# A change to a kernel

A Trainium2 kernel in raw Bass. Each change is traced through the code before it is run; then its result is given, and at the end why.

## The inputs

From the reference program:

~~~python
kernel_name = 'mk_dlrm_tower_d1_rec_r8_6da897'
~~~

The reference program's inputs, by name, type and shape:

~~~text
dense_ctx: float32 [2048, 16]
ids: int32 [2048, 39]
tbl_0: float32 [125000, 16]
tbl_1: float32 [125000, 16]
tbl_2: float32 [1250, 16]
tbl_3: float32 [125000, 16]
tbl_4: float32 [1000, 16]
tbl_5: float32 [1250, 16]
tbl_6: float32 [12500, 16]
tbl_7: float32 [1000, 16]
tbl_8: float32 [1000, 16]
tbl_9: float32 [125000, 16]
tbl_10: float32 [1250, 16]
tbl_11: float32 [1250, 16]
tbl_12: float32 [12500, 16]
tbl_13: float32 [1000, 16]
tbl_14: float32 [12500, 16]
tbl_15: float32 [1000, 16]
tbl_16: float32 [125000, 16]
tbl_17: float32 [125000, 16]
tbl_18: float32 [12500, 16]
tbl_19: float32 [12500, 16]
tbl_20: float32 [125000, 16]
tbl_21: float32 [1000, 16]
tbl_22: float32 [12500, 16]
tbl_23: float32 [12500, 16]
tbl_24: float32 [125000, 16]
tbl_25: float32 [12500, 16]
tbl_26: float32 [12500, 16]
tbl_27: float32 [12500, 16]
tbl_28: float32 [1250, 16]
tbl_29: float32 [12500, 16]
tbl_30: float32 [1000, 16]
tbl_31: float32 [1250, 16]
tbl_32: float32 [12500, 16]
tbl_33: float32 [1250, 16]
tbl_34: float32 [1000, 16]
tbl_35: float32 [12500, 16]
tbl_36: float32 [1000, 16]
tbl_37: float32 [1000, 16]
tbl_38: float32 [125000, 16]
W_top1: float32 [272, 512]
b_top1: float32 [512]
W_top2: float32 [512, 256]
b_top2: float32 [256]
W_top3: float32 [256, 1]
L0_rec_w0: float32 [39, 39, 128]
L0_rec_w1: float32 [39, 64, 128]
L0_rec_w2: float32 [39, 64, 128]
L0_rec_b0: float32 [128]
L0_rec_b1: float32 [128]
L0_rec_b2: float32 [128]
~~~

## The kernel

This version passes the check below.

~~~python
from contextlib import ExitStack
import concourse.bass as bass
from concourse import mybir
P = 128
B = 2048
F = 39
D = 16
S = 128
HALF = S // 2
BT = B // P
LANES = 4
Q = D // LANES
CHUNK = LANES * P
CHUNKS = BT * Q
ROT = 3
ROWS0 = ROT * F
ROTATIONS = list(range((F + 1) // 2))
T0 = -(-len(ROTATIONS) // ROT)
ROWS = F + ROT * T0
T1 = (F + 1) // 2
I0 = (T0 + 1) // 2
TILES0 = [tuple(range(2 * j, min(2 * j + 2, T0))) for j in range(I0)]
I1 = T1 // 2
PRODS = 8
HIS = 6
LOS = 4
SPREAD_PLACE = 5
TRANSPOSE_PLACE = 17
STACK_PLACE = 18
ROT_PLACE = 21
DIRECT1_PLACE = 0
RELU2_PLACE = 3
MAPS1_PLACE = 5
DIRECT0_PLACE = 6
GATHER_PLACE = 2
SUM_PLACE = 7
QUARTERS = [range(F * i // 4, F * (i + 1) // 4) for i in range(4)]
LAG = 4
H1 = 512
H2 = 256
DENSE = 16
M1 = H1 // P
M2 = H2 // P
NB = 512
BLOCKS = B // NB
ALU = mybir.AluOpType
ACT = mybir.ActivationFunctionType
F32 = mybir.dt.float32
I32 = mybir.dt.int32
F32R = mybir.dt.float32r
WHOLE, V, G = "whole", "V", "G"
KINDS1 = [V, G, WHOLE, G, V, G, WHOLE, G, V, WHOLE]
KINDS2 = [V, G, WHOLE, G, V, WHOLE, G, G, V, G]
MID = "TT0T000"
HEAD2 = I1 - MID.count("T")
LAYER1 = [(1, j, kind) for j, kind in enumerate(KINDS1)]
LAYER0 = [(0, j, WHOLE) for j in range(I0)]
LAYER2 = [(2, j, kind) for j, kind in enumerate(KINDS2)]
HEAD, TAIL = LAYER2[:HEAD2], LAYER2[HEAD2:]
MIDDLE = [(TAIL if x == "T" else LAYER0)[MID[:i].count(x)] for i, x in enumerate(MID)]
ITEMS = LAYER1 + MIDDLE + HEAD
FIRST_ITEMS = LAYER1 + LAYER0 + HEAD
LAST_ITEMS = LAYER1 + TAIL + HEAD + TAIL
TWICE = len(TAIL)
def count(items, kinds):
    return sum(kind in kinds for _, _, kind in items)
NI = len(ITEMS)
NS = count(ITEMS, (V, G))
STORED = (WHOLE, G)
NP = count(ITEMS, STORED)
WHOLE1, WHOLE2 = ([j for _, j, kind in layer if kind == WHOLE] for layer in (LAYER1, LAYER2))
SPLIT1, SPLIT2 = ([j for _, j, kind in layer if kind != WHOLE] for layer in (LAYER1, LAYER2))
ALL = (WHOLE, V, G)
assert Q % 2 == 0 and NP * Q % PRODS == 0 and NS * Q % HIS == 0 and NS * Q % LOS == 0 and len(TAIL) == 3
assert 2 * H1 <= len(SPLIT1) * 2 * S and M1 * H2 <= len(SPLIT2) * 2 * S
def wait_past(eng, sem, value):
    if not isinstance(value, int) or value > 0:
        eng.wait_ge(sem, value)
def before(c, kinds=ALL):
    start = count(LAYER0, kinds)
    if isinstance(c, int) and c == 0:
        return start
    return start + count(FIRST_ITEMS, kinds) + count(ITEMS, kinds) * (c - 1)
def items_of(c):
    if isinstance(c, int):
        return LAYER0 if c < 0 else FIRST_ITEMS if c == 0 else LAST_ITEMS if c == CHUNKS - 1 else ITEMS
    return ITEMS
def upto(c, k, kinds=ALL):
    own = count(items_of(c)[:k + 1], kinds)
    return own if isinstance(c, int) and c < 0 else before(c, kinds) + own
def at(c, layer, j, late=False):
    where = [k for k, item in enumerate(items_of(c)) if item[:2] == (layer, j)]
    return where[-1 if late else 0]
def place(items, k):
    return k - len(TAIL) if items is FIRST_ITEMS else k
def back(c, k, n, kinds=ALL):
    while True:
        for i in range(k - 1, -1, -1):
            n -= items_of(c)[i][2] in kinds
            if n == 0:
                return c, i
        if isinstance(c, int) and c < 0:
            return None
        c, k = c - 1, len(items_of(c - 1))
def dlrm_tower(nc, tables, ids, dense_t, ident, w0a, w0b, w1_whole, w2_whole, w_split, cin_bias, wt1, bt1,
               wt2, bt2, wt3, x0rows, logits, out):
    with ExitStack() as ctx:
        def sb(name, shape, dt=F32):
            return ctx.enter_context(nc.sbuf_tensor(name, shape, dt))
        def ps(name, shape, dt=F32):
            return ctx.enter_context(nc.psum_tensor(name, shape, dt))
        def sem(name):
            return ctx.enter_context(nc.semaphore(name))
        ident_sb = sb("ident_sb", [P, P])
        w0_sb = sb("w0_sb", [P, T0, S])
        w1_sb = sb("w1_sb", [P, 2 * len(WHOLE1), S])
        w2_sb = sb("w2_sb", [P, 2 * len(WHOLE2), S])
        w_hi = sb("w_hi", [P, NS, 2, S], F32R)
        w_lo = sb("w_lo", [P, NS, 2, S], F32R)
        cb_sb = sb("cb_sb", [P, 3])
        wt3_sb = sb("wt3_sb", [P, M2])
        bt1_sb = sb("bt1_sb", [P, M1])
        bt2_sb = sb("bt2_sb", [P, M2])
        ids_sb = sb("ids_sb", [P, F], I32)
        emb = sb("emb", [P, F, D])
        emb_rot = sb("emb_rot", [P, D, ROWS0])
        x0stack = sb("x0stack", [ROWS0, CHUNK])
        x0rot = sb("x0rot", [P, T0, CHUNK])
        x0rep = sb("x0rep", [P, TWICE + I1, 2, CHUNK])
        prod = sb("prod", [P, PRODS, 2, CHUNK])
        hi = sb("hi", [P, HIS, 2, CHUNK], F32R)
        lo = sb("lo", [P, LOS, 2, CHUNK], F32R)
        direct = sb("direct", [P, 2, 2, CHUNK])
        lanesum = sb("lanesum", [P, 2, CHUNK // 2])
        logit = sb("logit", [P, 2, P])
        ps_v = ps("ps_v", [P, 2, CHUNK])
        maps1 = ps("maps1", [P, CHUNK])
        maps2 = ps("maps2", [P, CHUNK])
        ps_z0 = ps("ps_z0", [P, CHUNK])
        ps_z1 = ps("ps_z1", [P, CHUNK])
        ps_z2 = ps("ps_z2", [P, CHUNK])
        ps_x = ps("ps_x", [P, CHUNK])
        stage0 = prod[:, 0:2, :, :].rearrange("p a b n -> p (a b n)")[:, 0:2 * T0 * S] \
            .rearrange("p (a g m) -> p a g m", a=2, m=S)
        stage = x0rep[:, 0:5, :, :].rearrange("p a b n -> p (a b n)")[:, 0:NS * 2 * S] \
            .rearrange("p (k g m) -> p k g m", g=2, m=S)
        once = x0rep[:, I1 - TWICE:I1, :, :].rearrange("p a b n -> p (a b n)")
        dense_sb = once[0:DENSE, 0:B]
        wt1_sb = once[:, B:B + 2 * H1].rearrange("p (k m) -> p k m", k=2)
        wt2_sb = x0rot[:, 0:2, :].rearrange("p a n -> p (a n)").rearrange("p (k m) -> p k m", k=M1)
        wt1d_sb = x0rot[0:DENSE, 2, 0:H1]
        all_logits = x0rep[:, 3:I1 - TWICE, :, :].rearrange("p a b n -> p (a b n)") \
            .rearrange("p (k n) -> p k n", k=2)
        hidden = x0rep[:, 0:3, :, :].rearrange("p a b n -> p (a b) n")
        y_sb = direct[0:1, :, :, :].rearrange("p a b n -> p (a b n)")
        w1_hi, w1_lo = (w[:, 0:2 * H1 // (2 * S), :, :].rearrange("p k g m -> p (k g m)")
                        .rearrange("p (k m) -> p k m", k=2) for w in (w_hi, w_lo))
        w2_hi, w2_lo = (w[:, NS - M1 * H2 // (2 * S):, :, :].rearrange("p k g m -> p (k g m)")
                        .rearrange("p (k m) -> p k m", k=M1) for w in (w_hi, w_lo))
        logit_hi, logit_lo = hi[:, 0, :, :], lo[:, 0, :, :]
        hidden_hi, hidden_lo = (x[:, 2:4, :, :].rearrange("p a b n -> p (a b) n") for x in (hi, lo))
        ps_h1 = (ps_v[:, 0, :], ps_v[:, 1, :], maps1[:, :], maps2[:, :])
        s_ids = [sem(f"s_ids{i}") for i in range(4)]
        s_cin_w = sem("s_cin_w")
        s_mlp_c = sem("s_mlp_c")
        s_mlp_w = sem("s_mlp_w")
        s_spill = sem("s_spill")
        s_reload = sem("s_reload")
        s_store = sem("s_store")
        s_rot_start = sem("s_rot_start")
        s_rot = sem("s_rot")
        s_rep = [sem(f"s_rep{j}") for j in range(I1)]
        s_gather = [sem(f"s_gather{i}") for i in range(4)]
        s_w0 = sem("s_w0")
        s_whi = sem("s_whi")
        s_wlo = sem("s_wlo")
        s_spread = sem("s_spread")
        s_xt = sem("s_xt")
        s_stack = sem("s_stack")
        s_prod = sem("s_prod")
        s_hi = sem("s_hi")
        s_lov = sem("s_lov")
        s_log = sem("s_log")
        s_used = sem("s_used")
        s_maps1 = sem("s_maps1")
        s_maps2 = sem("s_maps2")
        s_direct0 = sem("s_direct0")
        s_direct1 = sem("s_direct1")
        s_direct2 = sem("s_direct2")
        s_add = sem("s_add")
        s_sum = sem("s_sum")
        s_h1 = sem("s_h1")
        s_h1r = sem("s_h1r")
        s_h1_lo = sem("s_h1_lo")
        s_mlp_hi = sem("s_mlp_hi")
        s_mlp_lo = sem("s_mlp_lo")
        s_logit_hi = sem("s_logit_hi")
        s_logit_lo = sem("s_logit_lo")
        s_h2 = sem("s_h2")
        s_h2r = sem("s_h2r")
        s_y = sem("s_y")
        s_yc = sem("s_yc")
        s_out = sem("s_out")
        CIN_LOADS = 7
        ADDS = 2 * Q
        block = ctx.enter_context(nc.Block())
        def pair(parity, j):
            return x0rep[:, j + (TWICE if parity and j >= HEAD2 else 0), :, :]
        def wait_lo(eng, c, k):
            kind = items_of(c)[k][2]
            eng.wait_ge(s_lov if kind == V else s_log, upto(c, k, (kind,)))
        def wait_split_free(eng, c, k, buffers):
            past = back(c, k, buffers, (V, G))
            if past:
                eng.wait_ge(s_used, upto(*past))
        def slot_of(q, c, k, kinds, buffers):
            own = count(items_of(c)[:k], kinds)
            if isinstance(c, int) and c < 0:
                return own
            return (before(c if isinstance(c, int) and c == 0 else Q + q, kinds) + own) % buffers
        def split_slot(q, c, k, buffers):
            return slot_of(q, c, k, (V, G), buffers)
        def product_of(q, c, k):
            if items_of(c)[k][2] == V:
                return ps_v[:, :, :]
            return prod[:, slot_of(q, c, k, STORED, PRODS), :, :]
        def make_lo(eng, op, c, q, k, done):
            eng.wait_ge(s_hi, upto(c, k, (V, G)))
            wait_split_free(eng, c, k, LOS)
            op(lo[:, split_slot(q, c, k, LOS), :, :], product_of(q, c, k),
               hi[:, split_slot(q, c, k, HIS), :, :].bitcast(F32),
               ALU.subtract).then_inc(done, 1)
        def store_rows(eng, n, parity):
            eng.wait_ge(s_stack, n + 1)
            eng.nop(nofuse=True)
            if not isinstance(n, int) or n > 1:
                eng.wait_ge(s_prod, upto(n - 2, I1 - 1))
                eng.nop(nofuse=True)
            for at_row, rows in ((0, F), (F, ROWS - F)):
                eng.dma_start(x0rows[parity, at_row:at_row + rows, :], x0stack[0:rows, :]).then_inc(s_store, 16)
        def rotations(eng, n, parity):
            eng.wait_ge(s_store, 32 * (n + 1))
            eng.nop(nofuse=True)
            if not isinstance(n, int) or n > 0:
                c = n - 2
                eng.wait_ge(s_prod, upto(c, at(c, 0, I0 - 1)))
                eng.nop(nofuse=True)
            start = isinstance(n, int) and n == 0
            groups = ((0, 2, s_rot_start), (2, T0 - 2, s_rot)) if start else ((0, T0, s_rot),)
            for first, tiles, landed in groups:
                for i in range(ROT):
                    rows = x0rows[parity, T0 * i + first:T0 * i + first + 1, :]
                    rows = bass.AP(rows.tensor, rows.offset, [[CHUNK, F], [1, tiles * CHUNK]])
                    eng.dma_start(x0rot[F * i:F * (i + 1), first:first + tiles, :].rearrange("p a n -> p (a n)"),
                                  rows).then_inc(landed, 16)
        @block.sync
        def _(sp):
            def replicate(n, parity):
                c = n - 1
                for j in list(range(HEAD2, I1)) + list(range(HEAD2)):
                    if (not isinstance(n, int) or n > 0) and (2, j) in [x[:2] for x in items_of(c)]:
                        sp.wait_ge(s_prod, upto(c, at(c, 2, j)))
                        sp.nop(nofuse=True)
                    for i in range(2):
                        rows = x0rows[parity, 4 * j + 2 * i:4 * j + 2 * i + 1, :]
                        rows = bass.AP(rows.tensor, rows.offset, [[0, HALF], [1, 2 * CHUNK]])
                        sp.dma_start(pair(parity, j)[HALF * i:HALF * (i + 1), :, :].rearrange("p b n -> p (b n)"),
                                     rows).then_inc(s_rep[j], 16)
            def spill(t):
                sp.wait_ge(s_add, ADDS * (t + 1))
                sp.nop(nofuse=True)
                sp.dma_start(logits[:, :, bass.ds(P * t, P)], logit[:, :, :]).then_inc(s_spill, 16)
            def load_ids(t, i):
                first, fields = QUARTERS[i][0], len(QUARTERS[i])
                if not isinstance(t, int) or t > 0:
                    sp.wait_ge(s_gather[i], 16 * fields * t)
                    sp.nop(nofuse=True)
                sp.dma_start(ids_sb[:, first:first + fields],
                             ids[bass.ds(t, 1), :, first:first + fields].rearrange("o p f -> (o p) f")) \
                    .then_inc(s_ids[i], 16)
            def step(t, q):
                c = Q * t + q
                replicate(c + 1, (q + 1) % 2)
            for i in range(4):
                load_ids(0, i)
            for dst, src in ((stage, w_split.rearrange("p (k g) m -> p k g m", g=2)),
                             (stage0[:, 0, :, :], w0a), (stage0[:, 1, :, :], w0b),
                             (ident_sb[:, :], ident), (w1_sb[:, :, :], w1_whole),
                             (w2_sb[:, :, :], w2_whole), (cb_sb[:, :], cin_bias)):
                sp.dma_start(dst, src).then_inc(s_cin_w, 16)
            for dst, src in ((wt3_sb[:, :], wt3), (bt1_sb[:, :], bt1), (bt2_sb[:, :], bt2)):
                sp.dma_start(dst, src).then_inc(s_mlp_c, 16)
            for i in range(4):
                load_ids(1, i)
            sp.wait_ge(s_wlo, 1)
            store_rows(sp, 0, 0)
            rotations(sp, 0, 0)
            replicate(0, 0)
            store_rows(sp, 1, 1)
            rotations(sp, 1, 1)
            step(0, 0)
            load_ids(2, 0)
            load_ids(2, 1)
            step(0, 1)
            load_ids(2, 2)
            with sp.Fori(0, BT - 2) as t:
                step(t, 2)
                load_ids(t + 2, 3)
                step(t, 3)
                load_ids(t + 3, 0)
                step(t + 1, 0)
                load_ids(t + 3, 1)
                spill(t)
                step(t + 1, 1)
                load_ids(t + 3, 2)
            for q in range(2, Q):
                step(BT - 2, q)
            step(BT - 1, 0)
            spill(BT - 2)
            for q in range(1, Q - 1):
                step(BT - 1, q)
            end = CHUNKS - 1
            sp.wait_ge(s_prod, upto(end, at(end, 2, I1 - 1)))
            sp.dma_start(dense_sb, dense_t).then_inc(s_mlp_w, 16)
            sp.dma_start(wt1_sb, wt1[0:2 * P, :].rearrange("(k p) m -> p k m", p=P)).then_inc(s_mlp_w, 16)
            sp.dma_start(wt1d_sb, wt1[2 * P:, :]).then_inc(s_mlp_w, 16)
            sp.dma_start(wt2_sb, wt2.rearrange("(k p) m -> p k m", p=P)).then_inc(s_mlp_w, 16)
            sp.wait_ge(s_spill, 16 * (BT - 1))
            sp.wait_ge(s_prod, upto(end, at(end, 2, HEAD2 - 1)))
            sp.dma_start(all_logits[:, :, 0:P * (BT - 1)], logits[:, :, 0:P * (BT - 1)]).then_inc(s_reload, 16)
            sp.wait_ge(s_yc, BLOCKS)
            sp.dma_start(out.rearrange("b o -> o b"), y_sb).then_inc(s_out, 16)
            sp.wait_ge(s_out, 16)
        @block.gpsimd
        def _(pool):
            def gather(i, fields):
                for f in fields:
                    pool.indirect_dma_start(
                        emb[:, f, :], None, tables[f][:, :],
                        bass.IndirectOffsetOnAxis(ap=ids_sb[:, f:f + 1], axis=0)).then_inc(s_gather[i], 16)
            def lane_sums(t, q):
                c, half = Q * t + q, CHUNK // 2
                r = direct[:, q % 2, :, :]
                pool.wait_ge(s_direct0, c + 1)
                pool.wait_ge(s_direct1, c + 1)
                pool.wait_ge(s_direct2, c + 1)
                done = ADDS * t + (2 * q - 1 if q else 0)
                wait_past(pool, s_add, done)
                if q == 0:
                    pool.tensor_tensor(lanesum[:, :, :], r[:, :, 0:half], r[:, :, half:], ALU.add) \
                        .then_inc(s_add, 1)
                    pool.wait_ge(s_add, done + 1)
                else:
                    pool.tensor_tensor(lanesum[:, :, :], lanesum[:, :, :], r[:, :, 0:half], ALU.add) \
                        .then_inc(s_add, 1)
                    pool.wait_ge(s_add, done + 1)
                    pool.tensor_tensor(lanesum[:, :, :], lanesum[:, :, :], r[:, :, half:], ALU.add) \
                        .then_inc(s_add, 1)
                    pool.wait_ge(s_add, done + 2)
                pool.sem_inc(s_sum, 1)
                if q == Q - 1:
                    last = isinstance(t, int) and t == BT - 1
                    if last:
                        pool.wait_ge(s_prod, upto(c, at(c, 2, HEAD2 - 1)))
                    else:
                        wait_past(pool, s_spill, 16 * t)
                    pool.tensor_tensor(all_logits[:, :, P * t:] if last else logit[:, :, :],
                                       lanesum[:, :, 0:P], lanesum[:, :, P:half], ALU.add).then_inc(s_add, 1)
            def step(t, q, tile=None, i=None):
                c = Q * t + q
                items = items_of(c)
                mine = [k for k, (_, _, kind) in enumerate(items) if kind == G]
                start, summed = GATHER_PLACE if q == 2 else 0, SUM_PLACE
                fields = list(QUARTERS[i]) if tile is not None else []
                for n, k in enumerate(mine):
                    if n == summed and (not isinstance(c, int) or c > 0):
                        lane_sums(*((t, q - 1) if q else (t - 1, Q - 1)))
                    if n == start and fields:
                        pool.wait_ge(s_ids[i], 16 * (tile + 1))
                        pool.nop(nofuse=True)
                        pool.wait_ge(s_spread, ROT * tile)
                        pool.nop(nofuse=True)
                    make_lo(pool, pool.tensor_tensor, c, q, k, s_log)
                    if n >= start and fields:
                        take = -(-len(fields) // (len(mine) - n))
                        gather(i, fields[:take])
                        fields = fields[take:]
                assert not fields
            for i in range(4):
                pool.wait_ge(s_ids[i], 16)
                gather(i, QUARTERS[i])
            pool.wait_ge(s_spread, ROT)
            for i in range(2):
                pool.wait_ge(s_ids[i], 32)
                gather(i, QUARTERS[i])
            step(0, 0, 1, 2)
            step(0, 1, 1, 3)
            with pool.Fori(0, BT - 2) as t:
                step(t, 2, t + 2, 0)
                step(t, 3, t + 2, 1)
                step(t + 1, 0, t + 2, 2)
                step(t + 1, 1, t + 2, 3)
            step(BT - 2, 2)
            step(BT - 2, 3)
            for q in range(Q - 1):
                step(BT - 1, q)
            step(BT - 1, Q - 1)
            lane_sums(BT - 1, Q - 1)
        @block.vector
        def _(dve):
            def wait_prod_free(c, k):
                if items_of(c)[k][2] == V:
                    past = back(c, k, 1, (V,))
                    if past:
                        wait_lo(dve, *past)
                    return
                past = back(c, k, PRODS, STORED)
                if past is None:
                    return
                if items_of(past[0])[past[1]][2] == WHOLE:
                    dve.wait_ge(s_used, upto(*past))
                else:
                    wait_lo(dve, *past)
            def twice(x):
                return x[:, None, :].broadcast_to([P, 2, CHUNK])
            def rotate(n, j, out):
                if j == 0:
                    dve.wait_ge(s_xt, n + 1)
                start = isinstance(n, int) and n == 0
                if start and j == 0:
                    dve.wait_ge(s_rot_start, 16 * ROT)
                if j == (1 if start else 0):
                    dve.wait_ge(s_rot, 16 * ROT * (n + 1))
                tiles = len(TILES0[j])
                nc.vector.tensor_tensor(out[0:ROWS0, 0:tiles, :],
                                        ps_x[0:ROWS0, None, :].broadcast_to([ROWS0, tiles, CHUNK]),
                                        x0rot[0:ROWS0, 2 * j:2 * j + tiles, :], ALU.mult).then_inc(s_prod, 1)
            def product(c, q, k):
                layer, j, _ = items_of(c)[k]
                out = product_of(q, c, k)
                wait_prod_free(c, k)
                if layer == 0:
                    rotate(c + 1, j, out)
                    return
                chunk, parity, maps, made = c, q % 2, maps1, s_maps1
                if layer == 2:
                    maps, made = maps2, s_maps2
                    if j >= HEAD2 and k < at(c, 2, 0):
                        chunk, parity = c - 1, (q + 1) % 2
                if j == 0:
                    dve.wait_ge(made, 2 * (c + 1))
                dve.wait_ge(s_rep[j], 32 * (chunk + 1))
                nc.vector.tensor_tensor(out, pair(parity, j), twice(maps), ALU.mult) \
                    .then_inc(s_prod, 1)
            def step(t, q, late):
                c = Q * t + q
                items = items_of(c)
                for k, (layer, j, kind) in enumerate(items):
                    waits = items is LAST_ITEMS and (layer, j) == (2, 0)
                    while late and (late[0][3] <= k or waits or kind == V):
                        ago, q1, k1, _ = late.pop(0)
                        make_lo(dve, nc.vector.tensor_tensor, c - ago, q1, k1, s_lov)
                    product(c, q, k)
                    if kind == V:
                        late.append((0, q, k, k + LAG))
                return [(ago + 1, q1, k1, due - len(items)) for ago, q1, k1, due in late]
            dve.wait_ge(s_cin_w, 16 * CIN_LOADS)
            nc.vector.tensor_tensor(w0_sb[:, :, :], stage0[:, 0, :, :], stage0[:, 1, :, :], ALU.add) \
                .then_inc(s_w0, 1)
            dve.wait_ge(s_whi, 1)
            nc.vector.tensor_tensor(w_lo[:, :, :, :], stage, w_hi[:, :, :, :].bitcast(F32),
                                    ALU.subtract).then_inc(s_wlo, 1)
            dve.wait_ge(s_w0, 1)
            for j in range(I0):
                rotate(0, j, product_of(0, -1, j))
            late = []
            for q in range(Q):
                late = step(0, q, late)
            with dve.Fori(1, BT - 1) as t:
                for q in range(Q):
                    late = step(t, q, late)
            for q in range(Q):
                late = step(BT - 1, q, late)
            end = CHUNKS - 1
            for _, q, k, _ in late:
                make_lo(dve, nc.vector.tensor_tensor, end, q, k, s_lov)
            def subtract(dst, x, x_hi, done):
                nc.vector.tensor_tensor(dst, x, x_hi.bitcast(F32), ALU.subtract).then_inc(done, 1)
            dve.wait_ge(s_mlp_hi, 1)
            subtract(w1_lo, wt1_sb, w1_hi, s_mlp_lo)
            dve.wait_ge(s_mlp_hi, 2)
            subtract(w2_lo, wt2_sb, w2_hi, s_mlp_lo)
            def mlp(n):
                wait_past(dve, s_h2, M2 * n)
                for m in range(M1):
                    dve.wait_ge(s_h1r, 2 * (M1 * n + m + 1))
                    subtract(hidden_lo[:, m, :], hidden[:, m, :], hidden_hi[:, m, :], s_h1_lo)
                if not isinstance(n, int) or n < BLOCKS - 1:
                    dve.wait_ge(s_logit_hi, n + 1)
                    subtract(logit_lo, all_logits[:, :, bass.ds(NB * n + NB, NB)], logit_hi, s_logit_lo)
            mlp(0)
            with dve.Fori(1, BLOCKS - 1) as n:
                mlp(n)
            mlp(BLOCKS - 1)
        @block.scalar
        def _(act):
            def spread(t):
                for i in range(4):
                    act.wait_ge(s_gather[i], 16 * len(QUARTERS[i]) * (t + 1))
                wait_past(act, s_xt, Q * t)
                for i in range(ROT):
                    nc.scalar.activation(emb_rot[:, :, F * i:F * (i + 1)].rearrange("p d f -> p f d"),
                                         emb[:, :, :], ACT.Copy).then_inc(s_spread, 1)
            def stack_copy(n):
                act.wait_ge(s_xt, n + 1)
                wait_past(act, s_store, 32 * n)
                nc.scalar.activation(x0stack[:, :], ps_x[0:ROWS0, :], ACT.Copy).then_inc(s_stack, 1)
            def relu_maps(z, layer, rows, maps, contracted, done):
                act.wait_ge(s_used, contracted)
                for half in (0, HALF):
                    nc.scalar.activation(maps[half:half + HALF, :], z[rows:rows + HALF, :], ACT.Relu,
                                         bias=cb_sb[rows:rows + HALF, layer:layer + 1]).then_inc(done, 1)
            def relu_direct(z, layer, rows, parity, done):
                nc.scalar.activation(direct[rows:rows + HALF, parity, 0, :], z[rows:rows + HALF, :], ACT.Relu,
                                     bias=cb_sb[rows:rows + HALF, layer:layer + 1]).then_inc(done, 1)
            def relu2(c, parity, contracted):
                act.wait_ge(s_used, contracted)
                nc.scalar.activation(direct[:, parity, 1, :], ps_z2[:, :], ACT.Relu,
                                     bias=cb_sb[:, 2:3]).then_inc(s_direct2, 1)
            def round_hi(c, q, k):
                act.wait_ge(s_prod, upto(c, k))
                wait_split_free(act, c, k, HIS)
                nc.scalar.activation(hi[:, split_slot(q, c, k, HIS), :, :], product_of(q, c, k),
                                     ACT.Copy).then_inc(s_hi, 1)
            def step(t, q):
                c = Q * t + q
                items = items_of(c)
                more, first = items is not LAST_ITEMS, items is FIRST_ITEMS
                ahead = more and items_of(c + 1) is not LAST_ITEMS
                head = at(c, 2, 0)
                for k, (layer, j, kind) in enumerate(items):
                    if k == head:
                        if not first:
                            act.wait_ge(s_prod, upto(c, at(c, 2, I1 - 1)))
                        relu_maps(ps_z1, 1, HALF, maps2, upto(c, I1 - 1), s_maps2)
                    if kind != WHOLE:
                        round_hi(c, q, k)
                    if k == SPREAD_PLACE and q == 2 and ahead:
                        spread(t + 1)
                    if k == place(items, STACK_PLACE) and ahead:
                        stack_copy(c + 2)
                        store_rows(act, c + 2, q % 2)
                    if k == place(items, ROT_PLACE) and ahead:
                        rotations(act, c + 2, q % 2)
                    if k == head + DIRECT1_PLACE:
                        relu_direct(ps_z1, 1, 0, q % 2, s_direct1)
                    if k == head + RELU2_PLACE and not first:
                        relu2(c - 1, (q + 1) % 2, upto(c, at(c, 2, I1 - 1)))
                    if k == head + MAPS1_PLACE and more:
                        relu_maps(ps_z0, 0, 0, maps1, upto(c, at(c, 0, I0 - 1)), s_maps1)
                    if k == head + DIRECT0_PLACE and more:
                        wait_past(act, s_sum, c)
                        relu_direct(ps_z0, 0, HALF, (q + 1) % 2, s_direct0)
            act.wait_ge(s_cin_w, 16 * CIN_LOADS)
            nc.scalar.activation(w_hi[:, :, :, :], stage, ACT.Copy).then_inc(s_whi, 1)
            spread(0)
            stack_copy(0)
            relu_maps(ps_z0, 0, 0, maps1, I0, s_maps1)
            relu_direct(ps_z0, 0, HALF, 0, s_direct0)
            stack_copy(1)
            for q in range(Q):
                step(0, q)
            with act.Fori(1, BT - 1) as t:
                for q in range(Q):
                    step(t, q)
            for q in range(Q):
                step(BT - 1, q)
            end = CHUNKS - 1
            act.wait_ge(s_mlp_w, 16 * 4)
            act.wait_ge(s_used, upto(end, I1 - 1))
            nc.scalar.activation(w1_hi, wt1_sb, ACT.Copy).then_inc(s_mlp_hi, 1)
            relu2(end, end % 2, upto(end, len(LAST_ITEMS) - 1))
            nc.scalar.activation(w2_hi, wt2_sb, ACT.Copy).then_inc(s_mlp_hi, 1)
            act.wait_ge(s_mlp_c, 16 * 3)
            def mlp(n):
                for m in range(M1):
                    act.wait_ge(s_h1, M1 * n + m + 1)
                    if m == 0:
                        wait_past(act, s_h2, M2 * n)
                    for h in (hidden, hidden_hi):
                        nc.scalar.activation(h[:, m, :], ps_h1[m], ACT.Relu,
                                             bias=bt1_sb[:, m:m + 1]).then_inc(s_h1r, 1)
                if not isinstance(n, int) or n < BLOCKS - 1:
                    if isinstance(n, int) and n == BLOCKS - 2:
                        act.wait_ge(s_add, ADDS * BT)
                    nc.scalar.activation(logit_hi, all_logits[:, :, bass.ds(NB * n + NB, NB)],
                                         ACT.Copy).then_inc(s_logit_hi, 1)
                for m, z in enumerate((ps_z0, ps_z1)):
                    act.wait_ge(s_h2, M2 * n + m + 1)
                    if m == 0:
                        wait_past(act, s_y, n)
                    nc.scalar.activation(hidden[:, M1 + m, :], z[:, :], ACT.Relu,
                                         bias=bt2_sb[:, m:m + 1]).then_inc(s_h2r, 1)
                act.wait_ge(s_y, n + 1)
                if isinstance(n, int) and n == 0:
                    act.wait_ge(s_sum, CHUNKS)
                nc.scalar.activation(y_sb[0:1, bass.ds(NB * n, NB)], ps_z2[0:1, :], ACT.Copy).then_inc(s_yc, 1)
            mlp(0)
            with act.Fori(1, BLOCKS - 2) as n:
                mlp(n)
            mlp(BLOCKS - 2)
            mlp(BLOCKS - 1)
        @block.tensor
        def _(pe):
            def transposes(n, q, rotated):
                wait_past(pe, s_stack, n)
                wait_past(pe, s_prod, rotated)
                for d in range(LANES):
                    last = nc.tensor.transpose(ps_x[0:ROWS0, P * d:P * (d + 1)],
                                               emb_rot[:, LANES * q + d, :], ident_sb[:, :])
                last.then_inc(s_xt, 1)
            def whole(item, x, w, tiles, z, first, final, rows=P):
                pe.wait_ge(s_prod, item)
                for i, tile in enumerate(tiles):
                    last = nc.tensor.matmul(z[:, :], w[0:rows, tile, :], x[0:rows, i, :],
                                            start=first and i == 0, stop=final and i == len(tiles) - 1)
                last.then_inc(s_used, 1)
            def contract(c, q, k):
                layer, j, kind = items_of(c)[k]
                x = None if kind == V else product_of(q, c, k)
                z = (ps_z0, ps_z1, ps_z2)[layer]
                if j == 0:
                    wait_past(pe, (s_direct0, s_direct1, s_direct2)[layer], c + 1 if layer == 0 else c)
                if layer == 0:
                    whole(upto(c, k), x, w0_sb, TILES0[j], z, j == 0, j == I0 - 1, ROWS0)
                    return
                if kind == WHOLE:
                    w, wholes = (w1_sb, WHOLE1) if layer == 1 else (w2_sb, WHOLE2)
                    tile = 2 * wholes.index(j)
                    whole(upto(c, k), x, w, (tile, tile + 1), z, j == 0, j == I1 - 1)
                    return
                hi_slot, lo_slot = split_slot(q, c, k, HIS), split_slot(q, c, k, LOS)
                row = SPLIT1.index(j) if layer == 1 else len(SPLIT1) + SPLIT2.index(j)
                pe.wait_ge(s_hi, upto(c, k, (V, G)))
                for i in range(2):
                    for w in (w_lo, w_hi):
                        nc.tensor.matmul(z[:, :], w[:, row, i, :], hi[:, hi_slot, i, :],
                                         start=j == 0 and i == 0 and w is w_lo, stop=False)
                wait_lo(pe, c, k)
                for i in range(2):
                    last = nc.tensor.matmul(z[:, :], w_hi[:, row, i, :], lo[:, lo_slot, i, :],
                                            start=False, stop=j == I1 - 1 and i == 1)
                last.then_inc(s_used, 1)
            def step(t, q):
                c = Q * t + q
                items = items_of(c)
                ahead = items is not LAST_ITEMS and items_of(c + 1) is not LAST_ITEMS
                for k in range(len(items)):
                    if k == place(items, TRANSPOSE_PLACE) and ahead:
                        if q == Q - 2:
                            pe.wait_ge(s_spread, ROT * (t + 2))
                        transposes(c + 2, (q + 2) % Q, upto(c, at(c, 0, I0 - 1)))
                    contract(c, q, k)
            pe.wait_ge(s_cin_w, 16 * CIN_LOADS)
            pe.wait_ge(s_spread, ROT)
            transposes(0, 0, 0)
            pe.wait_ge(s_w0, 1)
            for k in range(I0):
                contract(-1, 0, k)
            transposes(1, 1, I0)
            pe.wait_ge(s_wlo, 1)
            for q in range(Q):
                step(0, q)
            with pe.Fori(1, BT - 1) as t:
                for q in range(Q):
                    step(t, q)
            for q in range(Q):
                step(BT - 1, q)
            pe.wait_ge(s_mlp_c, 16 * 3)
            pe.wait_ge(s_mlp_w, 16 * 4)
            pe.wait_ge(s_reload, 16)
            pe.wait_ge(s_direct0, CHUNKS)
            pe.wait_ge(s_direct1, CHUNKS)
            def three_passes(z, w_high, w_low, x_high, x_low, first, final):
                nc.tensor.matmul(z, w_low, x_high, start=first, stop=False)
                nc.tensor.matmul(z, w_high, x_high, start=False, stop=False)
                return nc.tensor.matmul(z, w_high, x_low, start=False, stop=final)
            def mlp(n):
                cols = bass.ds(NB * n, NB)
                wait_past(pe, s_h1r, 2 * M1 * n)
                start = isinstance(n, int) and n == 0
                if not start:
                    pe.wait_ge(s_logit_lo, n)
                for m in range(M1):
                    ms = slice(P * m, P * (m + 1))
                    for k in range(2):
                        if start:
                            nc.tensor.matmul(ps_h1[m], wt1_sb[:, k, ms], all_logits[:, k, cols], start=k == 0,
                                             stop=False)
                        else:
                            three_passes(ps_h1[m], w1_hi[:, k, ms], w1_lo[:, k, ms], logit_hi[:, k, :],
                                         logit_lo[:, k, :], k == 0, False)
                    nc.tensor.matmul(ps_h1[m], wt1d_sb[:, ms], dense_sb[:, cols], start=False, stop=True) \
                        .then_inc(s_h1, 1)
                wait_past(pe, s_h2r, M2 * n)
                if start:
                    pe.wait_ge(s_mlp_lo, 2)
                for k in range(M1):
                    pe.wait_ge(s_h1_lo, M1 * n + k + 1)
                    for m, z in enumerate((ps_z0, ps_z1)):
                        ms = slice(P * m, P * (m + 1))
                        last = three_passes(z[:, :], w2_hi[:, k, ms], w2_lo[:, k, ms], hidden_hi[:, k, :],
                                            hidden_lo[:, k, :], k == 0, k == M1 - 1)
                        if k == M1 - 1:
                            last.then_inc(s_h2, 1)
                wait_past(pe, s_yc, n)
                if isinstance(n, int) and n == 0:
                    pe.wait_ge(s_direct2, CHUNKS)
                for k in range(M2):
                    pe.wait_ge(s_h2r, M2 * n + k + 1)
                    last = nc.tensor.matmul(ps_z2[0:1, :], wt3_sb[:, k:k + 1], hidden[:, M1 + k, :],
                                            start=k == 0, stop=k == M2 - 1)
                last.then_inc(s_y, 1)
            mlp(0)
            with pe.Fori(1, BLOCKS) as n:
                mlp(n)
def kernel(**inputs):
    import numpy as np
    import concourse.bacc as bacc
    from concourse.bass_utils import run_bass_kernel_spmd as run
    f32 = np.float32
    x = {k: np.asarray(v) for k, v in inputs.items()}
    w0 = x["L0_rec_w0"]
    w0a, w0b = np.zeros((P, T0, S), f32), np.zeros((P, T0, S), f32)
    h = np.arange(F)
    for n, r in enumerate(ROTATIONS):
        i, t = divmod(n, T0)
        k = (h + r) % F
        w0a[i * F + h, t] = w0[h, k]
        if r:
            w0b[i * F + h, t] = w0[k, h]
    def pairs(w):
        full = np.zeros((2 * T1, HALF, S), f32)
        full[:F] = w
        by_half = full.reshape(I1, 2, 2, HALF, S).transpose(0, 2, 1, 3, 4)
        return np.ascontiguousarray(by_half.reshape(T1, P, S).transpose(1, 0, 2))
    swap = np.r_[HALF:S, 0:HALF]
    w1, w2 = pairs(x["L0_rec_w1"][:, :, swap]), pairs(x["L0_rec_w2"])
    def tiles(w, items):
        return np.ascontiguousarray(w[:, [2 * j + i for j in items for i in range(2)]])
    cin_bias = np.stack([x["L0_rec_b0"], x["L0_rec_b1"][swap], x["L0_rec_b2"]], axis=1)
    wt1 = x["W_top1"][np.r_[swap, S:S + S + DENSE]]
    arrays = {
        "ids": np.concatenate([x["ids"].reshape(BT, P, F), np.zeros((1, P, F), x["ids"].dtype)]),
        "dense_t": np.ascontiguousarray(x["dense_ctx"].T),
        "ident": np.eye(P, dtype=f32),
        "w0a": w0a,
        "w0b": w0b,
        "w1_whole": tiles(w1, WHOLE1),
        "w2_whole": tiles(w2, WHOLE2),
        "w_split": np.concatenate([tiles(w1, SPLIT1), tiles(w2, SPLIT2)], axis=1),
        "cin_bias": np.ascontiguousarray(cin_bias),
        "wt1": np.ascontiguousarray(wt1),
        "bt1": np.ascontiguousarray(x["b_top1"].reshape(M1, P).T),
        "wt2": x["W_top2"],
        "bt2": np.ascontiguousarray(x["b_top2"].reshape(M2, P).T),
        "wt3": np.ascontiguousarray(x["W_top3"].reshape(M2, P).T),
    }
    tables = {f"tbl_{f}": x[f"tbl_{f}"] for f in range(F)}
    nc = bacc.Bacc("TRN2", target_bir_lowering=False, num_devices=1)
    def dram(name, a):
        return nc.dram_tensor(name, a.shape, mybir.dt.from_np(a.dtype), kind="ExternalInput").ap()
    tbl_aps = [dram(f"tbl_{f}", tables[f"tbl_{f}"]) for f in range(F)]
    aps = {name: dram(name, a) for name, a in arrays.items()}
    out = nc.dram_tensor("out", (B, 1), F32, kind="ExternalOutput").ap()
    x0rows = nc.dram_tensor("x0rows", (2, ROWS, CHUNK), F32, kind="Internal").ap()
    logits = nc.dram_tensor("logits", (P, 2, P * (BT - 1)), F32, kind="Internal").ap()
    dlrm_tower(nc, tbl_aps, x0rows=x0rows, logits=logits, out=out, **aps)
    arrays.update(tables)
    r = run(nc, [arrays], core_ids=[0])
    return r.results[0]["out"]
~~~

## The check

Each version is built for the chip and then run in the instruction-level simulator with its race detector on. The run must end, and the outputs must be finite and agree with the reference within bounds. A version can fail by a data race, a semaphore race, a deadlock, NaN or inf, wrong values, a read of memory that it has not written, or a refusal by the build. The simulator fills memory that was never written with NaN and refuses most reads of bytes that still belong to an earlier tile.

## Change 1, to the kernel above

~~~diff
--- before.py
+++ after.py
@@ -248,11 +248,10 @@
             start = isinstance(n, int) and n == 0
             groups = ((0, 2, s_rot_start), (2, T0 - 2, s_rot)) if start else ((0, T0, s_rot),)
             for first, tiles, landed in groups:
-                for i in range(ROT):
-                    rows = x0rows[parity, T0 * i + first:T0 * i + first + 1, :]
-                    rows = bass.AP(rows.tensor, rows.offset, [[CHUNK, F], [1, tiles * CHUNK]])
-                    eng.dma_start(x0rot[F * i:F * (i + 1), first:first + tiles, :].rearrange("p a n -> p (a n)"),
-                                  rows).then_inc(landed, 16)
+                rows = x0rows[parity, first:first + 1, :]
+                rows = bass.AP(rows.tensor, rows.offset, [[T0 * CHUNK, ROT], [CHUNK, F], [1, tiles * CHUNK]])
+                eng.dma_start(x0rot[0:ROWS0, first:first + tiles, :].rearrange("p a n -> p (a n)"),
+                              rows).then_inc(landed, 16)
         @block.sync
         def _(sp):
             def replicate(n, parity):
@@ -261,11 +260,9 @@
                     if (not isinstance(n, int) or n > 0) and (2, j) in [x[:2] for x in items_of(c)]:
                         sp.wait_ge(s_prod, upto(c, at(c, 2, j)))
                         sp.nop(nofuse=True)
-                    for i in range(2):
-                        rows = x0rows[parity, 4 * j + 2 * i:4 * j + 2 * i + 1, :]
-                        rows = bass.AP(rows.tensor, rows.offset, [[0, HALF], [1, 2 * CHUNK]])
-                        sp.dma_start(pair(parity, j)[HALF * i:HALF * (i + 1), :, :].rearrange("p b n -> p (b n)"),
-                                     rows).then_inc(s_rep[j], 16)
+                    rows = x0rows[parity, 4 * j:4 * j + 1, :]
+                    rows = bass.AP(rows.tensor, rows.offset, [[2 * CHUNK, 2], [0, HALF], [1, 2 * CHUNK]])
+                    sp.dma_start(pair(parity, j).rearrange("p b n -> p (b n)"), rows).then_inc(s_rep[j], 16)
             def spill(t):
                 sp.wait_ge(s_add, ADDS * (t + 1))
                 sp.nop(nofuse=True)
@@ -428,9 +425,9 @@
                     dve.wait_ge(s_xt, n + 1)
                 start = isinstance(n, int) and n == 0
                 if start and j == 0:
-                    dve.wait_ge(s_rot_start, 16 * ROT)
+                    dve.wait_ge(s_rot_start, 16)
                 if j == (1 if start else 0):
-                    dve.wait_ge(s_rot, 16 * ROT * (n + 1))
+                    dve.wait_ge(s_rot, 16 * (n + 1))
                 tiles = len(TILES0[j])
                 nc.vector.tensor_tensor(out[0:ROWS0, 0:tiles, :],
                                         ps_x[0:ROWS0, None, :].broadcast_to([ROWS0, tiles, CHUNK]),
@@ -449,7 +446,7 @@
                         chunk, parity = c - 1, (q + 1) % 2
                 if j == 0:
                     dve.wait_ge(made, 2 * (c + 1))
-                dve.wait_ge(s_rep[j], 32 * (chunk + 1))
+                dve.wait_ge(s_rep[j], 16 * (chunk + 1))
                 nc.vector.tensor_tensor(out, pair(parity, j), twice(maps), ALU.mult) \
                     .then_inc(s_prod, 1)
             def step(t, q, late):
~~~

### Trace

1. The hunks in order.
 - `rotations`: three DMAs per group, each filling 39 partitions of `x0rot`, become one filling `x0rot[0:ROWS0]`. The source pattern is `[[T0*CHUNK, ROT],[CHUNK, F],[1, tiles*CHUNK]]`. Each group now gives one increment of 16 on `s_rot_start` or `s_rot`.
 - `replicate`: two DMAs per pair become one, with source `[[2*CHUNK,2],[0,HALF],[1,2*CHUNK]]` and destination all 128 partitions of `pair(parity, j)`. `s_rep[j]` gains 16 per chunk.
 - `rotate`: the waits drop from `16*ROT` to 16 and from `16*ROT*(n+1)` to `16*(n+1)`.
 - `product`: the wait drops from `32*(chunk+1)` to `16*(chunk+1)`.

2. Constants. `ROTATIONS` has 20 entries, so T0 = 7, ROWS = 39 + 21 = 60 and ROWS0 = 117. T1 = 20, I1 = 10, I0 = 4. `MID` holds three T, so HEAD2 = 7 and TWICE = 3. The tail pairs are j = 7, 8, 9.

3. Does the rotation source name the same rows? The old DMA i, partition f, began at row 7i + first + f and ran `tiles` rows. The new offset is row `first`, and the outer step 7*CHUNK gives row first + 7i + f. In flattened order, outer index i and middle index f land on partition 39i + f, which is the old `F * i` placement. The greatest row touched with first = 0, tiles = 7 is 14 + 38 + 6 = 58. With first = 2, tiles = 5 it is 2 + 14 + 38 + 4 = 58. Both lie below 60, so the access stays in bounds and reads only rows that `store_rows` wrote: rows 0..38, then 39..59.

4. Does the replication source match? Old i = 0 read rows 4j, 4j+1 into partitions 0..63; old i = 1 read rows 4j+2, 4j+3 into 64..127. The new outer step of 2*CHUNK is two rows, repeated 64 times through the zero step. For j = 9 the rows are 36..39, in bounds. Repetition is in the source only, and the Trainium skill's DMA page allows a source to repeat, while every destination element is named once.

5. Element counts. Rotation: 3*39*(7*512) = 117*3584 = 419328 on both sides; the start groups give 117*1024 and 117*2560 on both sides. Replication: 2*64*1024 = 128*1024. The shapes differ in rank, though: (3, 39, n) against (117, n), and (2, 64, 1024) against (128, 1024). Could the build insist on equal shapes? No printed line shows such a rule, and the Trainium skill does not say. This remains an open risk.

6. Are the destinations legal? Both take their partitions from dim 0, stepping one row, and the remaining dimension is contiguous in the partition: `"p a n -> p (a n)"` on a slice `first:first+tiles` has steps CHUNK and 1, and `pair` has the same nesting. The three-dimensional pattern is on the DRAM side, where stepping rows in a later dimension is harmless. Start partition 0 with 117 or 128 partitions fits.

7. Completion value. Does one DMA over fewer engines still reach 16? The outer dims 3 and 117 give k = 3; 2 and 128 give k = 2. By the Trainium skill's DMA page, the issuing sequencer writes the remaining 16 − k itself, so the full 16 still means all data landed. Descriptors per engine are a few dozen, far below 65535. The transfer is slower, and that alone orders nothing differently.

8. `s_rot_start` and `s_rot` by hand. n = 0: the start group brings `s_rot_start` to 16, and j == 0 waits 16. The second group brings `s_rot` to 16, and j == 1 waits 16*(0+1) = 16. n = 1: one DMA makes 32, and j == 0 waits 32. n = 63, the last, waits 1024 after 64 DMAs. No other line waits on these semaphores. Can two rotation DMAs share `s_rot` in flight? `rotations` for n > 0 waits `s_prod` up to the last layer-0 product of chunk n−2, which itself followed the `s_rot` wait of rotation n−1. So the earlier one has fully landed; this also protects `x0rot` from overwriting.

9. `s_rep[j]` by hand. Chunk 0: one DMA, 16, and both layer 1 and layer 2 wait 16*(0+1). Chunk 1: 32 against 16*2. The tail in `ITEMS` uses `chunk = c - 1`, so it waits 16*c, already passed. Chunk 63 waits 1024 after 64 DMAs. Only `product` waits here, so nothing still expects 32 per chunk.

10. Can increments of different chunks mix on `s_rep[j]`? For head j, `replicate(n)` waits `s_prod` at (2, j) of chunk n−1, after that chunk's `s_rep` wait. For tail j and n ≥ 2, it waits for the tail product in c = n−1, which follows layer 1 of c = n−1 and its wait for 16*n. For n = 1, `FIRST_ITEMS` holds no tail, so `replicate(1)` issues j = 7, 8, 9 with no wait, possibly while chunk 0's DMAs are unfinished.

11. Does that place newly fail? Formerly two chunk-0 increments of 16 and two chunk-1 increments of 16 faced a wait of 32; now one of each faces a wait of 16. Both come from the sync queue with identical shapes, in the same program order, with `store_rows(sp, 1, 1)` and `rotations(sp, 1, 1)` between. The Trainium skill warns that such completion is not FIFO on silicon. The form of the exposure is unchanged from the version that runs clean, with the same issuing queue and the same total per chunk reduced in proportion. The destinations differ: slots 7..9 for parity 0 and 10..12 for parity 1. It stays a residual risk, not a new certain fault.

12. DRAM reuse. `store_rows(n)` overwrites `x0rows[parity]` after `s_prod` reaches `upto(n - 2, I1 - 1)`, all ten layer-1 products of chunk n−2, each of which waited `s_rep[j]` for that chunk. Every merged replication read is therefore finished. The rotation reads of n−2 are covered by the earlier layer-0 products, which waited `s_rot`. At the end, the `once` region and `hidden` overwrite `x0rep` only after `s_prod` waits that are untouched.

13. Deadlock. Totals and waits shrink together, no wait was added, and the issue order of `sp` and `act` is the same with fewer instructions. Nothing new can block.

14. Weighing. Rows, partitions, totals and waits all agree. The riskiest new access is the full-tile write of `pair(parity, j)`, closed by `dve.wait_ge(s_rep[j], 16 * (chunk + 1))`. What remains is a possible builder objection to unequal ranks, and next the early tail replication of chunk 1. The forecast is that the version passes.

Verdict before the run: it passes the check (chance of passing: 73 in 100).

### Result

The version failed with a semaphore race.

~~~text
SemaphoreRace: SP (I-106) increments semaphore 119:s_rep7 from 16 to 32 and is not ordered after DVE (I-1678)'s wait for it >= 16, which can be met by SP (I-87) (incremented it to 16) and also by this update: on hardware the wait may pass after either.
~~~

## Trying a fix

Step 10 found it: `replicate(1)` issues j = 7, 8, 9 unwaited. I-106 raises `s_rep7` to 32, unordered after I-87's 16 or I-1678's wait. Step 7's two-engine count lets 14 arrive at once, which step 11 overlooks. Repair: make SP await each tail's first 16.

~~~diff
--- before.py
+++ after.py
@@ -260,4 +260,7 @@
                     if (not isinstance(n, int) or n > 0) and (2, j) in [x[:2] for x in items_of(c)]:
                         sp.wait_ge(s_prod, upto(c, at(c, 2, j)))
+                        sp.nop(nofuse=True)
+                    elif isinstance(n, int) and n == 1:
+                        sp.wait_ge(s_rep[j], 16)
                         sp.nop(nofuse=True)
                     rows = x0rows[parity, 4 * j:4 * j + 1, :]
~~~

The new branch runs only for the three tail pairs of `replicate(1)`, so their second 16 is ordered after the first. It waits on DMAs that SP has already issued, so it adds no cyclic wait. Head pairs and later tails follow products that passed their waits, and `s_rot` is ordered the same way. The remaining risk is another fault behind this one in the merged patterns, which the first run built and simulated this far. Chance of passing: 88 in 100.

The patched version passed the check.

The run confirms that the wait on `s_rep[j]` satisfies the check; the patched version was not run on a chip. It cures the reported fault by a real wait and keeps both merges. The run does not test the cause's blame on the 14 early increments. The message names only the missing order after DVE's wait. That the order after I-87's 16 was missing too follows from the rule below and from the patch, which adds only that order.

## Why change 1 failed

The settled rule for a wait for at least a count is that an increment which it did not count is safe when ordered after the wait, or after the increments that it counted. The patched version supplies the second order.

The passing kernel also lacks this wait. It used two 64-partition DMAs and a wait of 32; what made the checker accept that is not printed.

Chip harm is unclear, not run. The Trainium skill's DMA page warns that two in-flight DMAs on one semaphore can pass a wait early, and k = 2 posts 14 at once. But SP issues the second load only after `s_store` reaches 64. The chunk-1 stores counted there are issued after chunk 0's loads. If they too use engines 0 and 1, their strongly ordered increments land after the writes of those loads, and the patch then adds on a chip only an order that was already there.

The trace in hindsight. Step 11 dismissed what step 10 found as "unchanged from the version that runs clean" and "a residual risk". It assumed that halving both the count and the threshold preserved acceptance. It also ignored the change in engine count: the old outer dims of 64 give k = 16, while step 7 itself computed k = 2 for the new ones. No run shows whether that difference moved the checker.

Step 7's arithmetic holds for one DMA alone, but it left out that fewer engines change which partial counts arrive immediately, which matters when two DMAs share a semaphore. Step 12's "Every merged replication read is therefore finished" rests on the same ambiguous wait for pairs 7, 8 and 9 of chunk 0. Step 14 repeats that trust when it calls the write "closed" by `dve.wait_ge(s_rep[j], 16 * (chunk + 1))`, and it ranks a refusal over unequal ranks ahead of the real hazard. The build accepted the merged patterns, since the run reached the race detector and the patched version passed.

To carry over. When DMAs are merged and the semaphore threshold is lowered, recheck every refill on that semaphore, above all a first-trip one that skips its guard. Find the line that orders the next increment after the earlier wait, or after the increments which that wait counted, rather than inheriting the old version's pass.
